# A change to a kernel

A Trainium2 kernel in raw Bass. Each change is traced through the code before it is run; then its result is given, and at the end why.

## The inputs

From the reference program:

~~~python
kernel_name = 'mk_gnn_ffn_d1_gnn_r32_990c88'
~~~

The reference program's inputs, by name, type and shape:

~~~text
x: float32 [3125, 256]
src: int32 [50000]
dst: int32 [50000]
L0_gnn_Wq: float32 [256, 256]
L0_gnn_bq: float32 [256]
L0_gnn_Wk: float32 [256, 256]
L0_gnn_bk: float32 [256]
L0_gnn_Wv: float32 [256, 256]
L0_gnn_bv: float32 [256]
L0_gnn_Wo: float32 [256, 256]
L0_gnn_bo: float32 [256]
L0_gnn_W1: float32 [256, 512]
L0_gnn_b1: float32 [512]
L0_gnn_W2: float32 [512, 256]
L0_gnn_b2: float32 [256]
L0_gnn_bn1_g: float32 [256]
L0_gnn_bn1_b: float32 [256]
L0_gnn_bn2_g: float32 [256]
L0_gnn_bn2_b: float32 [256]
L0_ffn_router_w1: float32 [256, 128]
L0_ffn_router_b1: float32 [128]
L0_ffn_router_w2: float32 [128, 6]
L0_ffn_router_b2: float32 [6]
L0_ffn_expert_w1: float32 [6, 256, 256]
L0_ffn_expert_b1: float32 [6, 256]
L0_ffn_expert_w2: float32 [6, 256, 256]
L0_ffn_expert_b2: float32 [6, 256]
L0_ffn_expert_w3: float32 [6, 256, 256]
L0_ffn_expert_b3: float32 [6, 256]
~~~

## The kernel

This version passes the check below. Parts that the changes do not touch are left out, as marked.

~~~python
from contextlib import ExitStack
import concourse.bass as bass
from concourse import mybir
F32 = mybir.dt.float32
BF16 = mybir.dt.bfloat16
I32 = mybir.dt.int32
ALU = mybir.AluOpType
ACT = mybir.ActivationFunctionType
X = mybir.AxisListType.X
P = 128
N = 3125
D = 256
DC = D // P
HEADS = 8
HD = D // HEADS
E = 50000
NT = -(-N // P)
NTAIL = N - (NT - 1) * P
ET = -(-E // P)
ETAIL = E - (ET - 1) * P
SB = 16
BATCHES = -(-(ET + NT - 1) // SB)
STEPS = BATCHES * SB
TC = 98
TCH = -(-ET // TC)
CP = STEPS // 4
CCH = STEPS // CP
ROW = D + HEADS
AGG = ROW + 2 * HEADS
# ... lines 30 to 37 stand in the diff
NEG_SLOPE = 0.2
NC = 448
NCH = -(-N // NC)
NCT = N - (NCH - 1) * NC
FF = 512
FC = FF // P
NEXP = 6
RH = 128
def bcast(ap, shape):
    return ap.to_broadcast(shape)
def in_pairs(eng, n, body, peel=1):
    for j in range(min(2 * peel, n)):
        body(j, j % 2)
    if n // 2 > peel:
        with eng.Fori(peel, n // 2) as i:
            body(i * 2, 0)
            body(i * 2 + 1, 1)
    if n % 2 and n > 2 * peel:
        body(n - 1, 0)
class Alloc:
    def __init__(self, nc, ctx, phase):
        self.nc, self.ctx, self.phase = nc, ctx, phase
    def sb(self, name, shape, dt=F32):
        return self.ctx.enter_context(self.nc.sbuf_tensor(f"{self.phase}_{name}", shape, dt))
    def ps(self, name, shape, dt=F32):
        return self.ctx.enter_context(self.nc.psum_tensor(f"{self.phase}_{name}", shape, dt))
    def sem(self, name):
        return self.ctx.enter_context(self.nc.semaphore(f"{self.phase}_{name}"))
def apart(eng, passed):
    eng.sem_inc(passed, 1)
class Chain:
    def __init__(self, eng, sem):
        self.eng, self.sem, self.n = eng, sem, 0
    def link(self, ins):
        self.mark(ins)
        self.join()
    def mark(self, ins):
        ins.then_inc(self.sem, 1)
        self.n = self.n + 1
    def join(self):
        self.eng.wait_ge(self.sem, self.n)
def project_nodes(nc, a, io, keep):
    xnT, sTab, ident = keep["xnT"], keep["sTab"], keep["ident"]
    xN = a.sb("x_rows", [P, NT, D])
    wqkv = a.sb("wqkv", [P, DC, 3 * D])
# ... lines 83 to 91 left out
    psT = [a.ps(f"psT{i}", [P, 512]) for i in range(2)]
    psQKV = [a.ps(f"psQKV{i}", [P, 1024]) for i in range(2)]
# ... lines 94 to 111 left out
    def _(sp):
# ... lines 113 to 118 left out
        def store_row(j, k):
            sp.wait_ge(row_ready, j + 1)
            sp.dma_start(io["table"][bass.ds(j * P, P), :], qkv[:, k, 2 * D:]).then_inc(row_out[k], 16)
# ... lines 122 to 125 left out
    def _(pool):
        nc.gpsimd.memset(ident[:], 0.0).then_inc(id0, 1)
        pool.wait_ge(id0, 1)
        nc.gpsimd.affine_select(out=ident[:], in_=ident[:], compare_op=ALU.not_equal, fill=1.0, base=0,
                                pattern=[[-1, P]], channel_multiplier=1).then_inc(id_ready, 1)
        def keep_xnT(j, k):
            pool.wait_ge(xnT_ready, j + 1)
            apart(pool, go)
            nc.gpsimd.tensor_copy(xnT[:, :, bass.ds(j * P, P)],
# ... lines 135 to 137 left out
    def _(act):
# ... lines 139 to 144 left out
        def evacuate(j, k):
# ... lines 146 to 149 left out
            nc.scalar.copy(xnT_ring[:, k, :], psT[k][:, 0:D]).then_inc(xnT_ready, 1)
        in_pairs(act, NT, evacuate)
    @block.vector
    def _(dve):
        c = Chain(dve, chain)
        nc.vector.memset(xN[:, NT - 1, :], 0.0).then_inc(x_pad, 1)
        c.mark(nc.vector.memset(sTab[:, NT, :], 0.0))
# ... lines 157 to 160 left out
        c.join()
        for j in range(NT):
            c.mark(nc.vector.bn_aggr(meanvar[:, j, :], stats[:, j, :]))
        c.join()
        nc.vector.tensor_scalar(rstd[:], meanvar[:, :, 1], EPS, None, ALU.add).then_inc(var_ready, 1)
# ... lines 166 to 168 left out
        base = c.n
        def normalize(j, k):
            if not isinstance(j, int) or j >= 2:
                dve.wait_ge(xnT_done, j - 1)
            nc.vector.tensor_scalar(xn[:, k, :], xN[:, bass.ds(j, 1), :].rearrange("p a d -> p (a d)"), meanvar[:, bass.ds(j, 1), 0],
                                    rstd[:, bass.ds(j, 1)], ALU.subtract, ALU.mult).then_inc(xn_ready, 1)
        def heads(j, k):
            c.n = base + 4 * j
# ... lines 177 to 179 left out
            c.link(nc.vector.tensor_tensor(qkv[:, k, 0:3 * D], psQKV[k][:, 0:3 * D], bias[:], ALU.add))
            c.link(nc.vector.tensor_tensor(qk[:, k, :], qkv[:, k, 0:D], qkv[:, k, D:2 * D], ALU.mult))
            s = qkv[:, k, 3 * D:]
            c.link(nc.vector.tensor_reduce(s, qk[:, k, :].rearrange("p (h c) -> p h c", h=HEADS), X, ALU.add))
            c.link(nc.vector.tensor_scalar(s, s, float(HD) ** -0.5, None, ALU.mult))
            nc.vector.tensor_tensor(sTab[:, bass.ds(j, 1), :].rearrange("p a h -> p (a h)"), s, s, ALU.max).then_inc(row_ready, 1)
# ... lines 186 to 195 left out
        def transpose(j, k):
            pe.wait_ge(xn_ready, j + 1)
            if not isinstance(j, int) or j >= 2:
                pe.wait_ge(xnT_ready, j - 1)
            for c in range(DC):
                last = nc.tensor.transpose(psT[k][:, c * P:(c + 1) * P], xn[:, k, c * P:(c + 1) * P], ident[:])
            last.then_inc(xnT_done, 1)
# ... lines 203 to 217 left out
def plan_steps(nc, a, io, keep, plan):
# ... lines 219 to 240 left out
    dstB = a.sb("dst_over_heads", [P, 2, SB, HEADS])
# ... lines 242 to 247 left out
    eyeT = a.sb("eyeT", [P, SB, SB])
    psCount = a.ps("psCount", [P, 512])
    psSel = [a.ps(f"psSel{i}", [P, 512]) for i in range(5)]
    psDT = [a.ps(f"psDT{i}", [P, 512]) for i in range(2)]
# ... lines 252 to 280 left out
    def _(pool):
        nc.gpsimd.iota(tileI[:], pattern=[[TC, TCH]], base=0, channel_multiplier=1).then_inc(iotas, 1)
        nc.gpsimd.iota(stepI[:], pattern=[[1, STEPS]], base=0, channel_multiplier=0).then_inc(iotas, 1)
        nc.gpsimd.iota(iotaI[:], pattern=[[1, P]], base=0, channel_multiplier=0).then_inc(iotas, 1)
        nc.gpsimd.memset(eyeT[:], 0.0).then_inc(iotas, 1)
        pool.wait_ge(iotas, 4)
        nc.gpsimd.affine_select(out=eyeT[:], in_=eyeT[:], compare_op=ALU.not_equal, fill=1.0, base=0,
                                pattern=[[1, SB], [-1, SB]], channel_multiplier=0).then_inc(iotas, 1)
    def copy_back(act, b):
# ... lines 290 to 292 left out
        nc.scalar.copy(dstTs[:, b % 2, :], psDT[b % 2][:, 0:P]).then_inc(dT_copied, 1)
    @block.scalar
    def _(act):
        act.wait_ge(dst_ready, 1)
        for b in range(BATCHES):
# ... lines 298 to 300 left out
            nc.scalar.copy(dstB[:, k, :, :], bcast(dst[:, b * SB:(b + 1) * SB].unsqueeze(2), [P, SB, HEADS])).then_inc(dstB_ready, 1)
# ... lines 302 to 305 left out
    def _(dve):
# ... lines 307 to 319 left out
        c.join()
        c.mark(nc.vector.tensor_scalar(bound[:], stepF[:], float(P), float(P), ALU.mult, ALU.add))
# ... lines 322 to 327 left out
        c.link(nc.vector.scalar_tensor_tensor(firstKey[:], tileF[:], float(P), dstF[:, :, 0], ALU.mult, ALU.add))
# ... lines 329 to 331 left out
        c.link(nc.vector.tensor_scalar(tp[:], psCount[:, 0:STEPS], -1.0, 0.0, ALU.add, ALU.max))
        for k in range(TCH):
            c.mark(nc.vector.tensor_scalar(sel[:, k, :], tp[0:TC, :], tileF[:, k:k + 1], None, ALU.is_equal))
        c.join()
        nc.vector.tensor_tensor(wp[:], stepF[:], tp[:], ALU.subtract).then_inc(sel_ready, 1)
# ... lines 337 to 345 left out
        c.link(nc.vector.tensor_tensor(rel[:], dst[:], wp128[:], ALU.subtract))
        c.mark(nc.vector.tensor_copy(plan["rel16"][:], rel[:]))
        c.link(nc.vector.tensor_tensor(t1[:], dst[:], prev[:], ALU.is_equal))
        c.mark(nc.vector.scalar_tensor_tensor(plan["relHome"][:], t1[:], -1e6, rel[:], ALU.mult, ALU.add))
# ... lines 350 to 352 left out
        c.link(nc.vector.tensor_tensor(rel[:], prev[:], wp128[:], ALU.subtract))
        c.link(nc.vector.scalar_tensor_tensor(t2[:], rel[:], 0.0, t1[:], ALU.is_ge, ALU.mult))
        c.link(nc.vector.scalar_tensor_tensor(t1[:], rel[:], float(P), t2[:], ALU.is_lt, ALU.mult))
        c.link(nc.vector.scalar_tensor_tensor(t2[:], prev[:], 1.0, t1[:], ALU.add, ALU.mult))
        c.mark(nc.vector.tensor_scalar(plan["target"][:], t2[:], -1.0, None, ALU.add))
        c.join()
        c.mark(nc.vector.tensor_copy(plan["eye"][:], eyeT[:]))
        for b in range(BATCHES):
            k = b % 2
            dve.wait_ge(dT_copied, b + 1)
            c.link(nc.vector.tensor_tensor(t1[:, 0:P - 1], dstTs[:, k, 1:P], dstTs[:, k, 0:P - 1], ALU.not_equal))
            c.mark(nc.vector.tensor_scalar(plan["edgeBack"][:, b, P - 1:0:-1], t1[:, 0:P - 1], -BIG, None, ALU.mult))
            nc.vector.tensor_scalar(plan["edge"][:, b, 1:P], t1[:, 0:P - 1], -BIG, None, ALU.mult).then_inc(edge_ready, 1)
            dve.wait_ge(edge_ready, b + 1)
    @block.tensor
    def _(pe):
        pe.wait_ge(key_ready, TCH)
        for k in range(TCH):
            last = nc.tensor.matmul(psCount[:, 0:STEPS], ones[:], started[:, k, :], start=(k == 0), stop=(k == TCH - 1))
        last.then_inc(counted, 1)
        pe.wait_ge(sel_ready, 1)
        for n, rows in enumerate((srcF[:], dstF[:, :, 0:P], dstF[:, :, 1:P + 1], prevB[:], firstB[:])):
            for k in range(TCH):
                last = nc.tensor.matmul(psSel[n][:, 0:STEPS], rows[:, k, :], sel[:, k, :], start=(k == 0), stop=(k == TCH - 1))
            last.then_inc(selected, 1)
        for b in range(BATCHES):
            pe.wait_ge(dstB_ready, b + 1)
            if b >= 2:
                pe.wait_ge(dT_copied, b - 1)
            nc.tensor.transpose(psDT[b % 2][:, 0:P], dstB[:, b % 2, :, :].rearrange("p s h -> p (s h)"), ident[:]).then_inc(dT_done, 1)
def load_dense_weights(nc, sp, sem, io, wts):
    for name, key in (("Wo", "wo"), ("W1", "w1"), ("W2", "w2"), ("router_w1", "rw1")):
        sp.dma_start(wts[key][:], io[name].rearrange("(c p) n -> p c n", p=P)).then_inc(sem, 16)
    sp.dma_start(wts["rw2"][:], io["router_w2"]).then_inc(sem, 16)
    sp.dma_start(wts["rb2"][:], io["router_b2"].partition_broadcast(P)).then_inc(sem, 16)
    sp.dma_start(wts["eb3"][:], io["expert_b3"]).then_inc(sem, 16)
    with nc.allow_non_contiguous_dma(reason="columns of biases"):
        for name, key in (("bo", "bo"), ("b1", "b1"), ("b2", "b2"), ("bn1_g", "g1"), ("bn1_b", "c1"), ("bn2_g", "g2"), ("bn2_b", "c2")):
            sp.dma_start(wts[key][:], io[name].rearrange("(c p) -> p c", p=P)).then_inc(sem, 16)
        sp.dma_start(wts["rb1"][:], io["router_b1"].rearrange("(p c) -> p c", c=1)).then_inc(sem, 16)
        for name, key in (("expert_b1", "eb1"), ("expert_b2", "eb2")):
            for e in range(NEXP):
                sp.dma_start(wts[key][:, e, :], io[name][e, :].rearrange("(c p) -> p c", p=P)).then_inc(sem, 16)
def run_steps(nc, a, io, keep, plan, home, wts):
    ident, sTab = keep["ident"], keep["sTab"]
# ... lines 398 to 404 stand in the diff
    ssT = a.sb("ssT", [P, P])
    sd = a.sb("sd", [P, SB, HEADS])
    fwd = a.sb("fwd", [P, P])
    bwd = a.sb("bwd", [P, P])
    runT = a.sb("runT", [P, P])
    al = a.sb("al", [P, SB, HEADS])
    am = a.sb("am", [P, SB, HEADS])
    at = a.sb("at", [P, SB, HEADS])
# ... lines 413 to 422 stand in the diff
    weights_in = a.sem("weights_in")
    slots_ready = a.sem("slots_ready")
    go = a.sem("pool_passed")
    start = a.sem("start")
    hot_ready = a.sem("hot_ready")
    hotT_done = a.sem("hotT_done")
    hotT_ready = a.sem("hotT_ready")
    sd_done = a.sem("sd_done")
    sd_ready = a.sem("sd_ready")
    ss_ready = a.sem("ss_ready")
    ssT_done = a.sem("ssT_done")
    ssT_ready = a.sem("ssT_ready")
    runT_ready = a.sem("runT_ready")
    run_done = a.sem("run_done")
    arg_ready = a.sem("arg_ready")
    exp_ready = a.sem("exp_ready")
    eye_ready = a.sem("eye_ready")
    msg_ready = a.sem("msg_ready")
    home_done = a.sem("home_done")
    agg_done = a.sem("agg_done")
    home_added = a.sem("home_added")
    carry_copied = a.sem("carry_copied")
    carry_out = [a.sem(f"carry_out{i}") for i in range(RING)]
    chain = a.sem("dve_chain")
    block = a.ctx.enter_context(nc.Block())
    def past(b, first=1):
        return not isinstance(b, int) or b >= first
    def more(b, n):
        return not isinstance(b, int) or b + n < BATCHES
    def in_rounds(eng, body):
        for b in range(RING):
            body(b, b % RING, b // RING)
        with eng.Fori(1, BATCHES // RING) as i:
            for k in range(RING):
                body(i * RING + k, k, i)
        for b in range(BATCHES // RING * RING, BATCHES):
            body(b, b % RING, b // RING)
    def windows(engine, b, g):
        _, w = nc.values_load_multi_w_load_instructions(
            plan["windowI"][0:1, bass.ds(b * SB + g * G, G)], engines=[engine], min_val=0, max_val=NT,
            skip_runtime_bounds_check_because="a step minus its tile is a window")
        return w
    @block.gpsimd
    def _(pool):
        def batch(b, k, r):
            if past(b, RING):
                pool.wait_ge(agg_done, b * SB - RING * SB + G)
                apart(pool, go)
            nc.gpsimd.tensor_copy(srcS[:, k, :], plan["srcI"][:, bass.ds(b * SB, SB)]).then_inc(slots_ready, 1)
            pool.wait_ge(slots_ready, b + 1)
            apart(pool, go)
            for s in range(SB):
                if past(b, RING) and s and s % G == 0:
                    pool.wait_ge(agg_done, b * SB - RING * SB + s + G)
                    apart(pool, go)
                pool.indirect_dma_start(rows[k][:, s, 0:ROW], None, io["table"],
                                        bass.IndirectOffsetOnAxis(srcS[:, k, s:s + 1], 0)).then_inc(gathered[k][s // G], 16)
        in_rounds(pool, batch)
    @block.sync
    def _(sp):
        load_dense_weights(nc, sp, weights_in, io, wts)
        def store_carry(b, k, r):
            sp.wait_ge(carry_copied, b + 1)
            sp.dma_start(io["carries"][bass.ds(b * SB, SB), :], carrySb[:, k, :]).then_inc(carry_out[k], 16)
        in_rounds(sp, store_carry)
        for k in range(RING):
            sp.wait_ge(carry_out[k], 16 * len(range(k, BATCHES, RING)))
        sp.wait_ge(weights_in, 16 * (15 + 2 * NEXP))
    @block.scalar
    def _(act):
        def copy_scores(x, k, r):
            for g in range(NG):
                act.wait_ge(gathered[k][g], r * (16 * G) + 16 * G)
            if past(x):
                act.wait_ge(arg_ready, x)
            nc.scalar.copy(ss[:], rows[k][:, :, D:ROW]).then_inc(ss_ready, 1)
        def copy_scores_T(x):
            act.wait_ge(ssT_done, x + 1)
            nc.scalar.copy(ssT[:], psS[:]).then_inc(ssT_ready, 1)
        def copy_hot(x, g):
# ... lines 503 to 512 stand in the diff
        def prepare(x, k, r):
            copy_hot(x, 0)
            copy_hot(x, 1)
            copy_scores(x, k, r)
# ... lines 517 to 523 stand in the diff
                prepare(b + 1, (k + 1) % RING, r + (k + 1) // RING)
            act.wait_ge(agg_done, b * SB + SB)
            if past(b, RING):
                act.wait_ge(carry_out[k], r * 16)
            nc.scalar.copy(carrySb[:, k, :], psCarry[0:SB, 0:AGG]).then_inc(carry_copied, 1)
        prepare(0, 0, 0)
        in_rounds(act, batch)
    LINKS = 8
    @block.vector
# ... lines 533 to 539 stand in the diff
            dve.wait_ge(home_done, n + 1)
            if past(b) or s:
                dve.wait_ge(home_added, n)
            h = home[:, bass.ds(w, 1), :].rearrange("p a d -> p (a d)")
            nc.vector.tensor_tensor(h, h, psHome[(k * SB + s) % BANKS][:, 0:HOME], ALU.add).then_inc(home_added, 1)
        def one_hot(x, g):
            if past(x):
                dve.wait_ge(hotT_done, x * NG + g + 1 - NG)
            nc.vector.tensor_tensor(hot16[:, g, :, :], bcast(plan["iota16"][:].unsqueeze(1), [P, G, P]),
                                    bcast(plan["rel16"][:, bass.ds(x * SB + g * G, G)].unsqueeze(2), [P, G, P]),
                                    ALU.is_equal).then_inc(hot_ready, 1)
        def run_maxima(x):
            c.n = base + x * LINKS
            dve.wait_ge(ssT_ready, x + 1)
            edge = plan["edge"][:, bass.ds(x, 1), :].rearrange("p a e -> p (a e)")
            back = plan["edgeBack"][:, bass.ds(x, 1), :].rearrange("p a e -> p (a e)")
            c.mark(nc.vector.tensor_tensor_scan(fwd[:], edge, ssT[:], -BIG, ALU.add, ALU.max))
            c.link(nc.vector.tensor_tensor_scan(bwd[:, ::-1], back, ssT[:, ::-1], -BIG, ALU.add, ALU.max))
# ... lines 558 to 577 stand in the diff
                                    bcast(plan["isCarry"][:, bass.ds(x * SB, SB)].unsqueeze(2), [P, SB, SB]),
                                    ALU.mult).then_inc(eye_ready, 1)
        def home_one_hot(b, g):
            if past(b) or g >= 2:
                dve.wait_ge(agg_done, b * SB + g * G - G)
            nc.vector.tensor_tensor(hotHome[:, g % 2, :, :], bcast(plan["iota"][:].unsqueeze(1), [P, G, P]),
                                    bcast(plan["relHome"][:, bass.ds(b * SB + g * G, G)].unsqueeze(2), [P, G, P]),
                                    ALU.is_equal).then_inc(msg_ready, 1)
        def messages(b, k, g):
            if g == 0:
                dve.wait_ge(exp_ready, b + 1)
            v = rows[k][:, g * G:g * G + G, 0:D].rearrange("p s (h c) -> p s h c", h=HEADS)
            ex = bcast(rows[k][:, g * G:g * G + G, D:ROW].unsqueeze(3), [P, G, HEADS, HD])
            nc.vector.tensor_tensor(v, v, ex, ALU.mult).then_inc(msg_ready, 1)
        def batch(b, k, r):
            x, kx = b + 1, (k + 1) % RING
            w = windows(mybir.EngineType.DVE, b, 0)
            home_one_hot(b, 1)
            add_home(b, k, 0, w[0])
            messages(b, k, 1)
            add_home(b, k, 1, w[1])
            if more(b, 1):
                one_hot(x, 2)
            add_home(b, k, 2, w[2])
            if more(b, 1):
                one_hot(x, 3)
            add_home(b, k, 3, w[3])
            home_one_hot(b, 2)
            w = windows(mybir.EngineType.DVE, b, 1)
            add_home(b, k, 4, w[0])
            messages(b, k, 2)
            add_home(b, k, 5, w[1])
            if more(b, 1):
                run_maxima(x)
            add_home(b, k, 6, w[2])
# ... lines 613 to 628 stand in the diff
                messages(x, kx, 0)
            add_home(b, k, 14, w[2])
            if more(b, 2):
                one_hot(b + 2, 0)
            add_home(b, k, 15, w[3])
            if more(b, 2):
                one_hot(b + 2, 1)
# ... lines 636 to 642 stand in the diff
        messages(0, 0, 0)
        one_hot(1, 0)
        one_hot(1, 1)
        in_rounds(dve, batch)
    @block.tensor
    def _(pe):
        def transpose_scores(x):
            pe.wait_ge(ss_ready, x + 1)
            if past(x):
                pe.wait_ge(arg_ready, x)
            nc.tensor.transpose(psS[:], ss[:].rearrange("p s h -> p (s h)"), ident[:]).then_inc(ssT_done, 1)
        def transpose_hot(x, g):
            pe.wait_ge(hot_ready, x * NG + g + 1)
# ... lines 656 to 662 stand in the diff
            pe.wait_ge(hotT_ready, x * NG + g + 1)
            if g == 0 and past(x):
# ... lines 665 to 671 stand in the diff
            nc.tensor.transpose(psS[:], runT[:], ident[:]).then_inc(run_done, 1)
        def sum_steps(b, k, first, last):
            if first % G == 0:
                pe.wait_ge(msg_ready, b * NG * 2 + first // G * 2 + 2)
            for s in range(first, last):
                n = b * SB + s
                if past(b) or s >= BANKS:
                    pe.wait_ge(home_added, n + 1 - BANKS)
                nc.tensor.matmul(psHome[(k * SB + s) % BANKS][:, 0:AGG], hotHome[:, s // G % 2, s % G, :], rows[k][:, s, :],
                                 start=True, stop=True).then_inc(home_done, 1)
                if s == 0:
                    pe.wait_ge(eye_ready, b + 1)
                    if past(b):
                        pe.wait_ge(carry_copied, b)
                nc.tensor.matmul(psCarry[0:SB, 0:AGG], carryEye[:, k, s, :], rows[k][:, s, :],
                                 start=(s == 0), stop=(s == SB - 1)).then_inc(agg_done, 1)
        def batch(b, k, r):
            x = b + 1
            if not more(b, 1):
# ... lines 691 to 701 stand in the diff
            look_up(x, 1)
            transpose_hot(x, 3)
            sum_steps(b, k, 6, 8)
            look_up(x, 2)
            sum_steps(b, k, 8, 10)
            look_up(x, 3)
# ... lines 708 to 714 stand in the diff
        look_up(0, 0)
        transpose_hot(0, 2)
        look_up(0, 1)
        transpose_hot(0, 3)
        look_up(0, 2)
        look_up(0, 3)
        transpose_back(0)
        in_rounds(pe, batch)
MC = 4
W = MC * P
CHUNKS = -(-NT // MC)
LASTT = NT - (CHUNKS - 1) * MC
LASTN = N - (CHUNKS - 1) * W
def in_chunks(eng, body):
    full = CHUNKS - 1
    for m in range(2):
        body(m, m % 2, MC, W)
    with eng.Fori(1, full // 2) as i:
        body(i * 2, 0, MC, W)
        body(i * 2 + 1, 1, MC, W)
    body(full, full % 2, LASTT, LASTN)
def later(m, first):
    return not isinstance(m, int) or m >= first
def merge_attention(nc, a, io, keep, home, target, wts):
    ident, sTab, xnT = keep["ident"], keep["sTab"], keep["xnT"]
    cr = a.sb("carry_rows", [CP, CCH, AGG])
    vself = a.sb("vself", [P, NT, D])
    merged = a.sb("carry_sums", [P, NT, HOME])
    edge = a.sb("carry_edge", [HEADS, STEPS])
    back = a.sb("carry_edge_back", [HEADS, STEPS])
    mT = a.sb("carry_maxT", [HEADS, STEPS])
    fwd = a.sb("carry_fwd", [HEADS, STEPS])
    bwd = a.sb("carry_bwd", [HEADS, STEPS])
    run = a.sb("carry_run", [HEADS, STEPS])
    lastRow = a.sb("lastRow", [1, STEPS])
    one = a.sb("one", [1, 1])
    targetP = a.sb("targetP", [CP, CCH])
    lastP = a.sb("lastP", [CP, CCH])
    startI = a.sb("startI", [CP, NT], I32)
    startF = a.sb("startF", [CP, NT])
    iotaI = a.sb("iotaI", [P, P], I32)
    iota = a.sb("iotaM", [P, P])
    relC = a.sb("relC", [CP, NT, CCH])
    c1 = a.sb("c1", [CP, CCH, HEADS])
    c2 = a.sb("c2", [CP, CCH, HEADS])
# ... lines 760 to 772 left out
    psA = a.ps("psA", [P, 512])
    psB = a.ps("psB", [P, 512])
    psC = [a.ps(f"psC{i}", [P, 512]) for i in range(2)]
    psT = [a.ps(f"psAT{i}", [P, 512]) for i in range(2)]
    psO = [a.ps(f"psO{i}", [P, 512]) for i in range(2)]
# ... lines 778 to 808 left out
    def _(pool):
        nc.gpsimd.iota(startI[:], pattern=[[P, NT]], base=0, channel_multiplier=0).then_inc(iotas, 1)
        nc.gpsimd.iota(iotaI[:], pattern=[[1, P]], base=0, channel_multiplier=0).then_inc(iotas, 1)
        pool.wait_ge(v_in, 16)
        pool.wait_ge(scales_ready, 3)
        def self_part(m, k, tiles, nodes):
# ... lines 815 to 817 left out
            nc.gpsimd.tensor_tensor(selfp[:, k, 0:tiles, :].rearrange("p j (h c) -> p j h c", h=HEADS),
                                    vself[:, bass.ds(m * MC, tiles), :].rearrange("p j (h c) -> p j h c", h=HEADS),
                                    bcast(ex[2][:, bass.ds(m * MC, tiles), :].unsqueeze(3), [P, tiles, HEADS, HD]),
# ... lines 821 to 823 left out
    def _(act):
        act.wait_ge(cT_done, 1)
        nc.scalar.copy(mT[:], psA[0:HEADS, 0:STEPS]).then_inc(cT_ready, 1)
        act.wait_ge(carg_ready, 1)
        nc.scalar.activation(c3[:], c4[:], ACT.Exp).then_inc(cexp_ready, 1)
        def keep_sum(j, k):
            act.wait_ge(sum_done, j + 1)
            apart(act, go)
            nc.scalar.copy(merged[:, bass.ds(j, 1), :].rearrange("p a d -> p (a d)"), psC[k][:, 0:HOME]).then_inc(sum_kept, 1)
# ... lines 833 to 836 left out
        def evacuate(m, k, tiles, nodes):
            for c in range(DC):
# ... lines 839 to 841 left out
                nc.scalar.copy(attnT[:, k, c, 0:tiles * P], psT[c][:, 0:tiles * P]).then_inc(aT_ready, 1)
        in_chunks(act, evacuate)
    @block.tensor
    def _(pe):
        pe.wait_ge(loads, 16)
        for c in range(CCH):
            last = nc.tensor.transpose(psA[0:HEADS, c * CP:(c + 1) * CP], cr[:, c, ROW:ROW + HEADS], ident[0:CP, 0:CP])
# ... lines 849 to 883 left out
    def _(dve):
# ... lines 885 to 897 left out
        c.mark(nc.vector.tensor_tensor_scan(fwd[:], edge[:], mT[:], -BIG, ALU.add, ALU.max))
        c.link(nc.vector.tensor_tensor_scan(bwd[:, ::-1], back[:], mT[:, ::-1], -BIG, ALU.add, ALU.max))
# ... lines 900 to 904 left out
        c.mark(nc.vector.tensor_tensor(relC[:], bcast(targetP[:].unsqueeze(1), [CP, NT, CCH]),
                                       bcast(startF[:].unsqueeze(2), [CP, NT, CCH]), ALU.subtract))
        crun = psB[0:CP, 0:CCH * HEADS].rearrange("p (c h) -> p c h", h=HEADS)
        cmax, csd = cr[:, :, ROW:ROW + HEADS], cr[:, :, ROW + HEADS:AGG]
        c.mark(nc.vector.tensor_tensor(c1[:], cmax, csd, ALU.add))
        c.link(nc.vector.tensor_tensor(c2[:], crun, csd, ALU.add))
        c.mark(nc.vector.scalar_tensor_tensor(c3[:], c1[:], NEG_SLOPE, c1[:], ALU.mult, ALU.max))
        c.link(nc.vector.scalar_tensor_tensor(c4[:], c2[:], NEG_SLOPE, c2[:], ALU.mult, ALU.max))
        c.link(nc.vector.tensor_tensor(cmax, crun, bcast(lastP[:].unsqueeze(2), [CP, CCH, HEADS]), ALU.mult))
        nc.vector.tensor_tensor(c4[:], c3[:], c4[:], ALU.subtract).then_inc(carg_ready, 1)
# ... lines 915 to 917 left out
        nc.vector.tensor_tensor(cr[:, :, D:ROW], cr[:, :, D:ROW], c3[:], ALU.mult).then_inc(rows_ready, 1)
        def one_hot(j, k):
            if not isinstance(j, int) or j >= 2:
                dve.wait_ge(sum_done, j - 1)
            nc.vector.tensor_tensor(hotC[:, k, :, :], bcast(iota[0:CP, :].unsqueeze(1), [CP, CCH, P]),
                                    bcast(relC[:, bass.ds(j, 1), :].rearrange("p a c -> p (a c)").unsqueeze(2), [CP, CCH, P]),
                                    ALU.is_equal).then_inc(hot_ready, 1)
        in_pairs(dve, NT, one_hot)
        sd = sTab[:, 0:NT, :]
        dve.wait_ge(sum_kept, NT)
        for n, t in enumerate((home[:, 0:NT, :], merged[:])):
            c.link(nc.vector.tensor_scalar(tmp[:], t[:, :, D:ROW], 0.5, -BIG, ALU.is_lt, ALU.mult))
            c.link(nc.vector.tensor_tensor(tmp[:], tmp[:], t[:, :, ROW:HOME], ALU.add))
            c.link(nc.vector.tensor_tensor(tmp[:], tmp[:], sd, ALU.add))
            c.link(nc.vector.scalar_tensor_tensor(al[n][:], tmp[:], NEG_SLOPE, tmp[:], ALU.mult, ALU.max))
        c.link(nc.vector.tensor_scalar(tmp[:], sd, 2.0, None, ALU.mult))
        c.link(nc.vector.scalar_tensor_tensor(al[2][:], tmp[:], NEG_SLOPE, tmp[:], ALU.mult, ALU.max))
        c.link(nc.vector.tensor_tensor(mx[:], al[0][:], al[1][:], ALU.max))
        c.link(nc.vector.tensor_tensor(mx[:], mx[:], al[2][:], ALU.max))
        for n in range(3):
            nc.vector.tensor_tensor(al[n][:], al[n][:], mx[:], ALU.subtract).then_inc(arg_ready, 1)
        dve.wait_ge(exp_ready, 3)
        c.mark(nc.vector.tensor_tensor(den[:], home[:, 0:NT, D:ROW], ex[0][:], ALU.mult))
        c.link(nc.vector.tensor_tensor(mx[:], merged[:, :, D:ROW], ex[1][:], ALU.mult))
        c.link(nc.vector.tensor_tensor(den[:], den[:], mx[:], ALU.add))
        c.link(nc.vector.tensor_tensor(den[:], den[:], ex[2][:], ALU.add))
# ... lines 944 to 947 left out
        base = c.n
        LINKS = 3 + DC
        def combine(m, k, tiles, nodes):
            c.n = base + m * LINKS
            t = bass.ds(m * MC, tiles)
# ... lines 953 to 956 left out
            c.mark(nc.vector.tensor_tensor(heads(out), heads(home[:, t, 0:D]), bcast(ex[0][:, t, :].unsqueeze(3), [P, tiles, HEADS, HD]), ALU.mult))
            c.link(nc.vector.tensor_tensor(heads(other), heads(merged[:, t, 0:D]), bcast(ex[1][:, t, :].unsqueeze(3), [P, tiles, HEADS, HD]), ALU.mult))
            c.link(nc.vector.tensor_tensor(out, out, other, ALU.add))
            dve.wait_ge(self_ready, m + 1)
            nc.vector.tensor_tensor(out, out, selfp[:, k, 0:tiles, :], ALU.add).then_inc(attn_ready, 1)
        def residual(m, k, tiles, nodes):
            c.n = base + m * LINKS + 3
            for o in range(DC):
                dve.wait_ge(proj_done, m * DC + o + 1)
                h = xnT[:, o, bass.ds(m * W, tiles * P)]
                nc.vector.scalar_tensor_tensor(h, psO[o][:, 0:tiles * P], wts["bo"][:, o:o + 1], h, ALU.add, ALU.add).then_inc(resid_done, 1)
                dve.wait_ge(resid_done, m * DC + o + 1)
                apart(dve, passed)
                c.link(nc.vector.bn_stats(stats[:, o, bass.ds(m, 1), :].rearrange("p a s -> p (a s)"), xnT[:, o, bass.ds(m * W, nodes)]))
# ... lines 971 to 974 left out
def batch_norm_scale(nc, c, dve, act_sems, stats, norm, gain, shift):
# ... lines 976 to 978 left out
    c.join()
    nc.vector.tensor_scalar(norm["var"][:], norm["mv"][:, :, 1], EPS, None, ALU.add).then_inc(var_ready, 1)
# ... lines 981 to 984 left out
    c.link(nc.vector.tensor_tensor(norm["shift"][:], shift, norm["var"][:], ALU.subtract))
def feed_forward(nc, a, io, keep, wts):
# ... lines 987 to 991 left out
    psF = [a.ps(f"psF{i}", [P, 512]) for i in range(4)]
    psY = [a.ps(f"psY{i}", [P, 512]) for i in range(4)]
# ... lines 994 to 1029 left out
    def _(pe):
        def up(m, k, tiles, nodes):
            pe.wait_ge(h_ready, m + 1)
            for f in range(FC):
                if later(m, 1):
                    pe.wait_ge(relu_done, m * FC + f + 1 - FC)
                for c in range(DC):
                    last = nc.tensor.matmul(psF[f][:, 0:nodes], wts["w1"][:, c, f * P:(f + 1) * P],
                                            xnT[:, c, bass.ds(m * W, nodes)], start=(c == 0), stop=(c == DC - 1))
                last.then_inc(ff_done, 1)
        def down(m, k, tiles, nodes):
            for o in range(DC):
                if later(m, 2):
                    pe.wait_ge(y_added, m * DC + o + 1 - 2 * DC)
                for f in range(FC):
                    if o == 0:
                        pe.wait_ge(relu_done, m * FC + f + 1)
                    last = nc.tensor.matmul(psY[2 * k + o][:, 0:nodes], wts["w2"][:, f, o * P:(o + 1) * P],
# ... lines 1048 to 1054 left out
    def _(dve):
        c = Chain(dve, chain)
        batch_norm_scale(nc, c, dve, (var_ready, std_ready), wts["stats1"], norm, wts["g1"][:], wts["c1"][:])
        base = c.n
        def normalize(m, k, tiles, nodes):
            for o in range(DC):
                h = xnT[:, o, bass.ds(m * W, nodes)]
                last = nc.vector.tensor_scalar(h, h, norm["scale"][:, o:o + 1], norm["shift"][:, o:o + 1], ALU.mult, ALU.add)
            last.then_inc(h_ready, 1)
        in_chunks(dve, normalize)
        def add(m, k, tiles, nodes):
            for o in range(DC):
                dve.wait_ge(y_done, m * DC + o + 1)
                h = xnT[:, o, bass.ds(m * W, nodes)]
                nc.vector.scalar_tensor_tensor(h, psY[2 * k + o][:, 0:nodes], wts["b2"][:, o:o + 1], h, ALU.add, ALU.add).then_inc(y_added, 1)
                dve.wait_ge(y_added, m * DC + o + 1)
                apart(dve, passed)
                last = nc.vector.bn_stats(wts["stats2"][:, o, bass.ds(m, 1), :].rearrange("p a s -> p (a s)"), h)
        in_chunks(dve, add)
def route_and_mix(nc, a, io, keep, wts):
# ... lines 1075 to 1104 left out
    psT = [a.ps(f"psX{i}", [P, 512]) for i in range(2)]
    psR = a.ps("psR", [P, 512])
    psL = a.ps("psL", [P, 512])
    psH = [a.ps(f"psH{i}", [P, 512]) for i in range(2)]
    psE = [a.ps(f"psE{i}", [P, 512]) for i in range(2)]
# ... lines 1110 to 1143 left out
    def _(sp):
        def store(m, k, tiles, nodes):
            if tiles == MC:
                sp.wait_ge(e_added, (m + 1) * STORES * HALVES)
                sp.dma_start(io["out"][bass.ds(m * W, W), :].rearrange("(j p) d -> p j d", p=P), xN[:, bass.ds(m * MC, MC), :]).then_inc(out_done, 16)
# ... lines 1149 to 1154 left out
    def _(pool):
        nc.gpsimd.iota(iotaI[:], pattern=[[1, NEXP]], base=0, channel_multiplier=0).then_inc(iotas, 1)
# ... lines 1157 to 1167 left out
    def _(act):
# ... lines 1169 to 1173 left out
        def copy_x2T(x, k, tiles, nodes):
            for c in range(DC):
# ... lines 1176 to 1178 left out
                nc.scalar.copy(x2T[:, k, c, 0:tiles * P], psT[c][:, 0:tiles * P]).then_inc(x2T_ready, 1)
# ... lines 1180 to 1188 left out
        def copy_gate(x, k, tiles, nodes):
            act.wait_ge(gT_done, x + 1)
            nc.scalar.copy(gateT[:, k, 0:tiles * P], psR[0:NEXP, 0:tiles * P]).then_inc(gT_ready, 1)
# ... lines 1192 to 1293 left out
    def _(dve):
# ... lines 1295 to 1299 left out
        base = c.n
        NORM_LINKS = HALVES + 2 * MC + 1
        GATE_LINKS = 9 + 4 * MC
        LINKS = NORM_LINKS + GATE_LINKS
        def add_y(x, k, tiles, nodes):
            if later(x, 2):
                dve.wait_ge(yT_done, x - 1)
            for o in range(DC):
                last = nc.vector.tensor_scalar(y[:, k, o, 0:tiles * P], xnT[:, o, bass.ds(x * W, tiles * P)], norm["scale"][:, o:o + 1],
                                               norm["shift"][:, o:o + 1], ALU.mult, ALU.add)
            last.then_inc(y_ready, 1)
        def layer_norm(x, k, tiles, nodes):
            c.n = base + x * LINKS
            dve.wait_ge(yT_done, x + 1)
            for b in range(halves(tiles)):
                w = min(2, tiles - 2 * b)
                v = xN[:, bass.ds(x * MC + 2 * b, w), :].rearrange("p j d -> p (j d)")
                c.mark(nc.vector.tensor_tensor(v, v, psT[b][:, 0:w * D], ALU.add))
            c.join()
            apart(dve, passed)
            for j in range(tiles):
                c.mark(nc.vector.bn_stats(st[:, k, j, :], xN[:, bass.ds(x * MC + j, 1), :].rearrange("p a d -> p (a d)")))
            c.join()
# ... lines 1323 to 1325 left out
            c.join()
            nc.vector.tensor_scalar(va[:, k, 0:tiles], mv[:, k, 0:tiles, 1], EPS, None, ALU.add).then_inc(lnvar_ready, 1)
# ... lines 1328 to 1331 left out
            for j in range(tiles):
                last = nc.vector.tensor_scalar(x2[:, k, j, :], xN[:, bass.ds(x * MC + j, 1), :].rearrange("p a d -> p (a d)"), mv[:, k, j, 0:1],
                                               rs[:, k, j:j + 1], ALU.subtract, ALU.mult)
            last.then_inc(x2_ready, 1)
            assert tiles < MC or not isinstance(x, int) or c.n == base + x * LINKS + NORM_LINKS
        def softmax(x, k, tiles, nodes):
            c.n = base + x * LINKS + (NORM_LINKS if tiles == MC else halves(tiles) + 2 * tiles + 1)
# ... lines 1339 to 1341 left out
            c.link(nc.vector.tensor_tensor(L, psL[:, 0:tiles * 8].rearrange("p (j e) -> p j e", e=8)[:, :, 0:NEXP], bcast(wts["rb2"][:].unsqueeze(1), [P, tiles, NEXP]), ALU.add))
            c.link(nc.vector.tensor_reduce(red[:, 0:tiles], L, X, ALU.max))
            nc.vector.tensor_tensor(L, L, r3, ALU.subtract).then_inc(larg_ready, 1)
            dve.wait_ge(lexp_ready, x + 1)
            c.link(nc.vector.tensor_reduce(red[:, 0:tiles], le[:, 0:tiles, 0:NEXP], X, ALU.add))
# ... lines 1347 to 1351 left out
            c.join()
# ... lines 1353 to 1355 left out
            c.join()
            nc.vector.tensor_tensor(dw[:, 0:tiles], top[:, 0:tiles, 1], top[:, 0:tiles, 0], ALU.subtract).then_inc(warg_ready, 1)
            c.mark(nc.vector.tensor_copy(topf[:, 0:tiles, 0:2], topi[:, 0:tiles, 0:2]))
            dve.wait_ge(wexp_ready, x + 1)
            c.link(nc.vector.tensor_scalar(w1[:, 0:tiles], ew[:, 0:tiles], 1.0, None, ALU.add))
# ... lines 1361 to 1363 left out
            c.join()
# ... lines 1365 to 1367 left out
            c.join()
            nc.vector.tensor_tensor(gate[:, k, 0:tiles, :], gate[:, k, 0:tiles, :], hit[:, 0:tiles, :], ALU.add).then_inc(gate_ready, 1)
            assert tiles < MC or not isinstance(x, int) or c.n == base + x * LINKS + LINKS, c.n
        def add_group(m, k, tiles, group):
            for b in range(halves(tiles)):
                seq = m * STORES * HALVES + group * halves(tiles) + b
                dve.wait_ge(e_done, seq + 1)
                if group == 0:
                    w = min(2, tiles - 2 * b)
                    x = xN[:, bass.ds(m * MC + 2 * b, w), :].rearrange("p j d -> p (j d)")
                    nc.vector.tensor_tensor(x, x, psE[b][:, 0:w * D], ALU.add).then_inc(e_added, 1)
                    continue
                dve.wait_ge(e_added, seq + 1 - halves(tiles))
                for j in range(2 * b, min(2 * b + 2, tiles)):
                    x = xN[:, bass.ds(m * MC + j, 1), :].rearrange("p a d -> p (a d)")
                    last = nc.vector.scalar_tensor_tensor(x, psE[b][:, (j % 2) * D:(j % 2 + 1) * D], gate[:, k, j, group - 1:group], x, ALU.mult, ALU.add)
# ... lines 1384 to 1398 left out
def build(nc, io):
    with ExitStack() as ctx:
        a = Alloc(nc, ctx, "all")
        io["table"] = nc.dram_tensor("node_table", [NT * P, ROW], F32, kind="Internal").ap()
        io["carries"] = nc.dram_tensor("carries", [STEPS, AGG], F32, kind="Internal").ap()
        keep = dict(xnT=a.sb("xnT", [P, DC, NT * P]), sTab=a.sb("sTab", [P, NT + 1, HEADS]), ident=a.sb("ident", [P, P]))
        wts = dict(wo=a.sb("wo", [P, DC, D]), w1=a.sb("w1", [P, DC, FF]), w2=a.sb("w2", [P, FC, D]),
# ... lines 1406 to 1412 left out
        with ExitStack() as edges:
            b = Alloc(nc, edges, "edges")
            home = b.sb("home", [P, NT + 1, HOME])
            target = b.sb("target", [P, STEPS])
            with ExitStack() as steps:
                b = Alloc(nc, steps, "plan")
                plan = dict(srcI=b.sb("step_srcI", [P, STEPS], I32), windowI=b.sb("windowI", [1, STEPS], I32),
# ... lines 1420 to 1422 left out
                            iota=b.sb("iota", [P, P]), iota16=b.sb("iota16", [P, P], BF16), eye=b.sb("eye", [P, SB, SB]))
                with ExitStack() as phase:
                    plan_steps(nc, Alloc(nc, phase, "planning"), io, keep, plan)
                with ExitStack() as phase:
                    run_steps(nc, Alloc(nc, phase, "steps"), io, keep, plan, home, wts)
            with ExitStack() as phase:
                merge_attention(nc, Alloc(nc, phase, "merge"), io, keep, home, target, wts)
# ... lines 1430 to 1455 left out
~~~

## The check

Each version is built for the chip and then run in the instruction-level simulator with its race detector on. The run must end, and the outputs must be finite and agree with the reference within bounds. A version can fail by a data race, a semaphore race, a deadlock, NaN or inf, wrong values, a read of memory that it has not written, or a refusal by the build. The simulator fills memory that was never written with NaN and refuses most reads of bytes that still belong to an earlier tile.

## Change 1, to the kernel above

~~~diff
--- before.py
+++ after.py
@@ -30,8 +30,9 @@
 HOME = ROW + HEADS
 G = 4
 NG = SB // G
+PARTS = 3
 RING = 3
-BANKS = 3
+BANKS = 4
 BIG = 1e30
 FAR = 65536.0
 EPS = 1e-5
@@ -398,7 +399,9 @@
     rows = [a.sb(f"rows{i}", [P, SB, AGG]) for i in range(RING)]
     srcS = a.sb("src_slots", [P, RING, SB], I32)
     hot16 = a.sb("hot16", [P, NG, G, P], BF16)
-    hotT = a.sb("hotT", [P, 2, G, P])
+    hotT = a.sb("hotT", [P, 2, G, P], BF16)
+    sParts = a.sb("s_parts", [P, NT + 1, PARTS, HEADS], BF16)
+    sRest = a.sb("s_rest", [P, NT + 1, HEADS])
     hotHome = a.sb("hotHome", [P, 2, G, P])
     carryEye = a.sb("carryEye", [P, RING, SB, SB])
     ss = a.sb("ss", [P, SB, HEADS])
@@ -413,10 +416,10 @@
     ar = a.sb("ar", [P, SB, HEADS])
     carrySb = a.sb("carrySb", [SB, RING, AGG])
     ident16 = a.sb("ident16", [P, P], BF16)
-    psHot = [a.ps(f"psHot{i}", [P, G, P], BF16) for i in range(2)]
+    psHot = a.ps("psHot", [P, 2, G, P], BF16)
     psS = a.ps("psS", [P, P])
     psM = psS[:].rearrange("p (s h) -> p s h", h=HEADS)
-    psD = a.ps("psD", [P, SB, HEADS])
+    psD = a.ps("psD", [P, SB, PARTS * HEADS])
     psHome = [a.ps(f"psHome{i}", [P, 512]) for i in range(BANKS)]
     psCarry = a.ps("psCarry", [P, 512])
     gathered = [[a.sem(f"gathered{i}_{g}") for g in range(NG)] for i in range(RING)]
@@ -503,10 +506,7 @@
             act.wait_ge(hotT_done, x * NG + g + 1)
             if past(x) or g >= 2:
                 act.wait_ge(sd_done, x * NG + g - 1)
-            nc.scalar.copy(hotT[:, g % 2, :, :], psHot[g % 2][:]).then_inc(hotT_ready, 1)
-        def copy_sd(x):
-            act.wait_ge(sd_done, x * NG + NG)
-            nc.scalar.copy(sd[:], psD[:]).then_inc(sd_ready, 1)
+            nc.scalar.copy(hotT[:, g % 2, :, :], psHot[:, g % 2, :, :]).then_inc(hotT_ready, 1)
         def exponent(x, k):
             act.wait_ge(arg_ready, x + 1)
             nc.scalar.activation(rows[k][:, :, D:ROW], ar[:], ACT.Exp).then_inc(exp_ready, 1)
@@ -517,7 +517,6 @@
             copy_scores_T(x)
             copy_hot(x, 2)
             copy_hot(x, 3)
-            copy_sd(x)
             exponent(x, k)
         def batch(b, k, r):
             if more(b, 1):
@@ -533,7 +532,12 @@
     def _(dve):
         c = Chain(dve, chain)
         nc.vector.tensor_copy(ident16[:], ident[:]).then_inc(start, 1)
-        c.link(nc.vector.memset(home[:], 0.0))
+        c.mark(nc.vector.memset(home[:], 0.0))
+        c.link(nc.vector.tensor_copy(sParts[:, :, 0, :], sTab[:]))
+        c.link(nc.vector.tensor_tensor(sRest[:], sTab[:], sParts[:, :, 0, :], ALU.subtract))
+        c.link(nc.vector.tensor_copy(sParts[:, :, 1, :], sRest[:]))
+        c.link(nc.vector.tensor_tensor(sRest[:], sRest[:], sParts[:, :, 1, :], ALU.subtract))
+        nc.vector.tensor_copy(sParts[:, :, 2, :], sRest[:]).then_inc(start, 1)
         base = c.n
         def add_home(b, k, s, w):
             n = b * SB + s
@@ -558,20 +562,29 @@
             if past(x):
                 dve.wait_ge(run_done, x)
             nc.vector.tensor_tensor(runT[:], fwd[:], bwd[:], ALU.max).then_inc(runT_ready, 1)
-        def exponents(x, k):
+        def dst_scores(x):
+            dve.wait_ge(sd_done, x * NG + NG)
+            nc.vector.tensor_reduce(sd[:], psD[:].rearrange("p s (t h) -> p s h t", t=PARTS), X, ALU.add).then_inc(sd_ready, 1)
+        def edge_scores(x):
             c.n = base + x * LINKS + 2
             dve.wait_ge(sd_ready, x + 1)
             dve.wait_ge(ss_ready, x + 1)
             if past(x):
                 dve.wait_ge(exp_ready, x)
-            c.link(nc.vector.tensor_tensor(at[:], ss[:], sd[:], ALU.add))
+            c.mark(nc.vector.tensor_tensor(at[:], ss[:], sd[:], ALU.add))
             dve.wait_ge(run_done, x + 1)
+            c.mark(nc.vector.tensor_tensor(am[:], psM, sd[:], ALU.add))
+        def leaky_scores(x, k):
+            c.n = base + x * LINKS + 4
+            c.join()
             c.mark(nc.vector.scalar_tensor_tensor(al[:], at[:], NEG_SLOPE, at[:], ALU.mult, ALU.max))
-            c.link(nc.vector.tensor_tensor(am[:], psM, sd[:], ALU.add))
-            c.link(nc.vector.scalar_tensor_tensor(am[:], am[:], NEG_SLOPE, am[:], ALU.mult, ALU.max))
+            c.mark(nc.vector.scalar_tensor_tensor(am[:], am[:], NEG_SLOPE, am[:], ALU.mult, ALU.max))
             last = bcast(plan["isLast"][:, bass.ds(x * SB, SB)].unsqueeze(2), [P, SB, HEADS])
             c.mark(nc.vector.tensor_tensor(rows[k][:, :, ROW:ROW + HEADS], psM, last, ALU.mult))
-            c.link(nc.vector.tensor_tensor(rows[k][:, :, ROW + HEADS:], sd[:], last, ALU.mult))
+            c.mark(nc.vector.tensor_tensor(rows[k][:, :, ROW + HEADS:], sd[:], last, ALU.mult))
+        def exponents(x):
+            c.n = base + x * LINKS + 8
+            c.join()
             nc.vector.tensor_tensor(ar[:], al[:], am[:], ALU.subtract).then_inc(arg_ready, 1)
         def carry_masks(x, k):
             nc.vector.tensor_tensor(carryEye[:, k, :, :], plan["eye"][:],
@@ -613,16 +626,22 @@
             home_one_hot(b, 3)
             w2 = windows(mybir.EngineType.DVE, b, 2)
             add_home(b, k, 7, w[3])
+            add_home(b, k, 8, w2[0])
             messages(b, k, 3)
-            for s in range(G):
-                add_home(b, k, 8 + s, w2[s])
+            add_home(b, k, 9, w2[1])
             if more(b, 1):
-                exponents(x, kx)
+                dst_scores(x)
+            add_home(b, k, 10, w2[2])
+            if more(b, 1):
+                edge_scores(x)
+            add_home(b, k, 11, w2[3])
+            if more(b, 1):
+                leaky_scores(x, kx)
             w = windows(mybir.EngineType.DVE, b, 3)
-            if more(b, 1):
-                carry_masks(x, kx)
             add_home(b, k, 12, w[0])
             if more(b, 1):
+                exponents(x)
+                carry_masks(x, kx)
                 home_one_hot(x, 0)
             add_home(b, k, 13, w[1])
             if more(b, 1):
@@ -636,7 +655,10 @@
         for g in range(NG):
             one_hot(0, g)
         run_maxima(0)
-        exponents(0, 0)
+        dst_scores(0)
+        edge_scores(0)
+        leaky_scores(0, 0)
+        exponents(0)
         assert c.n == base + LINKS
         carry_masks(0, 0)
         home_one_hot(0, 0)
@@ -656,7 +678,7 @@
             if past(x) or g >= 2:
                 pe.wait_ge(hotT_ready, x * NG + g - 1)
             for s in range(G):
-                last = nc.tensor.transpose(psHot[g % 2][:, s, :], hot16[:, g, s, :], ident16[:])
+                last = nc.tensor.transpose(psHot[:, g % 2, s, :], hot16[:, g, s, :], ident16[:])
             last.then_inc(hotT_done, 1)
         def look_up(x, g):
             w = windows(mybir.EngineType.PE, x, g)
@@ -665,7 +687,7 @@
                 pe.wait_ge(sd_ready, x)
             for s in range(g * G, g * G + G):
                 last = nc.tensor.matmul(psD[:, s, :], hotT[:, g % 2, s % G, :],
-                                        sTab[:, bass.ds(w[s % G], 1), :].rearrange("p a h -> p (a h)"), start=True, stop=True)
+                                        sParts[:, bass.ds(w[s % G], 1), :, :].rearrange("p a t h -> p (a t h)"), start=True, stop=True)
             last.then_inc(sd_done, 1)
         def transpose_back(x):
             pe.wait_ge(runT_ready, x + 1)
@@ -691,11 +713,11 @@
                 for g in range(NG):
                     sum_steps(b, k, g * G, g * G + G)
                 return
+            sum_steps(b, k, 0, 2)
             transpose_hot(x, 0)
-            transpose_hot(x, 1)
-            sum_steps(b, k, 0, 2)
             transpose_scores(x)
             sum_steps(b, k, 2, 4)
+            transpose_hot(x, 1)
             look_up(x, 0)
             transpose_hot(x, 2)
             sum_steps(b, k, 4, 6)
@@ -708,7 +730,7 @@
             transpose_back(x)
             sum_steps(b, k, 10, 12)
             sum_steps(b, k, 12, 16)
-        pe.wait_ge(start, 1)
+        pe.wait_ge(start, 2)
         transpose_hot(0, 0)
         transpose_hot(0, 1)
         transpose_scores(0)
~~~

### Trace

1. Diff, in order.
   - Constants: `PARTS = 3` is added and `BANKS` goes from 3 to 4.
   - SBUF: `hotT` becomes BF16; `sParts` and `sRest` are new.
   - PSUM: the two `psHot` tensors become one `[P, 2, G, P]` BF16 tensor; `psD` widens to 24 columns per step.
   - ScalarE: `copy_hot` reads the merged `psHot`; `copy_sd` and its call are removed.
   - VectorE start: `home` memset becomes a mark, a three-way BF16 split of `sTab` is added, and `start` gets a second increment.
   - VectorE scores: `exponents` is split into `dst_scores`, `edge_scores`, `leaky_scores` and `exponents`; its batch and prologue order changes, and `messages(b, k, 3)` and the carry mask move.
   - TensorE: transposes target the merged `psHot`, `look_up` uses `sParts`, the batch moves `transpose_hot(x, 0)` and `(x, 1)`, and the prologue waits `start` for 2.

2. Does PSUM still fit? `psHot` is 2·4·128·2 = 2048 bytes, one full bank. `psS` is 512 bytes, `psD` 16·24·4 = 1536 bytes, `psHome` four full banks, `psCarry` one. With each in its own bank that makes 1+1+1+4+1 = 8, the number available per partition in the Trainium skill's PSUM page. It fits.

3. SBUF change: `hotT` falls from 4096 to 2048 bytes per partition. `sParts` adds 26·3·8·2 = 1248 and `sRest` 26·8·4 = 832. Net growth is 32 bytes, which is small.

4. Who writes `sParts` before `look_up` reads it? Part 0 comes from `sTab`; `sRest` gets the remainder; part 1 and a second remainder follow, each through `c.link`. The final copy increments `start` to 2, and TensorE opens with `pe.wait_ge(start, 2)`. Parts 0 and 1 were joined before part 2 was issued. The three BF16 parts are summed by `tensor_reduce` into an fp32 `sd`, so about 24 mantissa bits survive. Operands of `look_up` are BF16 against BF16, with 24 output columns. Closed.

5. Chain count per batch: `run_maxima` adds a mark and a link, giving 2. `edge_scores` starts at `base + x * LINKS + 2` and adds two marks, giving 4. `leaky_scores` starts at 4, joins, and adds four marks, giving 8. `exponents` starts at 8 and joins. `LINKS = 8` and the prologue assert agree. `sd` is overwritten by the next `dst_scores` only after that join, so its last readers have finished.

6. With `BANKS = 4`, is the home bank reused safely? `(k * SB + s) % 4` equals `s % 4`, and successive steps rotate through all four. The matmul waits `home_added, n + 1 - BANKS`; for n = 4 that is 1, meaning step 0 was added. Closed by that line.

7. Removing `copy_sd` takes ScalarE's wait `sd_done, x * NG + NG` with it. `dst_scores` now has this same wait and increments `sd_ready`; `look_up` waits `sd_ready, x` at group 0 before writing `psD` again. VectorE reads one PSUM input there. Nothing is lost.

8. Can one bank hold both `psHot` halves? In the prologue TensorE runs `transpose_hot(0, 0)` and `transpose_hot(0, 1)`. The second waits `hot_ready` 2 only, since its `hotT_ready` wait is skipped for x = 0, g = 1. ScalarE's `copy_hot(0, 0)` starts at `hotT_done` 1. A TensorE write to half 1 and a ScalarE read of half 0 can therefore overlap in the same bank and quadrants. The Trainium skill's PSUM page calls for ordering by bank and quadrant, even for disjoint columns. This is unordered, and whether it overlaps depends on the one-hot's pace against the copy's. It is a possible fault.

9. Now the TensorE batch order at b = 0, x = 1. The new order is `sum_steps(b, k, 0, 2)`, `transpose_hot(x, 0)`, `transpose_scores(x)`, `sum_steps(b, k, 2, 4)`, `transpose_hot(x, 1)`. What does each await? After the prologue `hotT_done` is 4. `transpose_hot(1, 0)` waits `hot_ready` 5 and `hotT_ready` 3; VectorE's prologue issues `one_hot(1, 0)`, so it runs and `hotT_done` becomes 5.

10. Next on the queue is `transpose_scores(1)`: `pe.wait_ge(ss_ready, x + 1)`, that is 2. The only increment is in ScalarE's `copy_scores`, which gave 1 for x = 0. The second must come from `prepare(1, 1, 0)`. Does that reach `copy_scores`? Its printed order is `copy_hot(x, 0)`, `copy_hot(x, 1)`, `copy_scores(x, k, r)`, and the diff leaves these lines alone.

11. `copy_hot(1, 0)` waits `hotT_done` 5, which is met. `copy_hot(1, 1)` waits `act.wait_ge(hotT_done, x * NG + g + 1)`, that is 6. The sixth increment is from `transpose_hot(1, 1)`, which now stands on TensorE behind `transpose_scores(1)`. TensorE waits for `ss_ready` 2 from ScalarE; ScalarE waits for `hotT_done` 6 from TensorE. Each engine's waits block its later instructions, and the skill's reordering on TensorE concerns weight loads only, not matmuls.

12. Could another engine supply either value? `hotT_done` is incremented only in `transpose_hot`, `ss_ready` only in `copy_scores`. No printed line elsewhere increments them. Before the change both hot transposes preceded `transpose_scores`, so the sixth increment came first. The cycle is closed at the first batch with no dependence on timing.

13. The remaining moves: `messages(b, k, 3)` now follows `add_home(b, k, 8, ...)`, while step 8 needs `msg_ready` 6, reached by `messages(b, k, 2)`; no cycle there. `dst_scores` precedes `add_home` 10, and `look_up(x, 3)` precedes `sum_steps(b, k, 10, 12)`, so that order is consistent.

14. Weighing: the bank overlap in step 8 lies earlier in program order but rests on timing and on how it is detected. The circular wait in step 11 occurs on every schedule in the first batch. The forecast is a hang with TensorE at `transpose_scores(1)` and ScalarE at `copy_hot(1, 1)`; a reported bank conflict in `psHot` is the second possibility.

Verdict before the run: it deadlocks (chance of passing: 3 in 100).

### Result

The version failed with a data race.

~~~text
PsumBankConflict: PSUM bank conflict (core 0): Activation READ(steps_psHot) and the earlier PE WRITE(steps_psHot) both use PSUM bank 0, partitions 0-31, and nothing orders them: the earlier instruction is PE instruction #208 and engine Activation is only synchronized with PE instructions through #204.
Prior Instruction I-3983 :  PE Matmult out=[dt.bfloat16@steps_psHot_set+896:[[1024, 128], [1, 128]]] in=[dt.bfloat16@steps_ident16_set:[[128, 128], [1, 128]], dt.bfloat16@steps_hot16_set+896:[[2048, 128], [1, 128]]] start_tensor_calc=True stop_tensor_calc=True is_transpose=True tile_size=(128, 128) tile_position=(0, 0)  update:S[steps_hotT_done]++1
Current Instruction I-1562 : ACT TensorCopy wait:S[steps_hotT_done]>=1 out=[dt.bfloat16@steps_hotT_set:[[1024, 128], [1, 512]]] in=[dt.bfloat16@steps_psHot_set:[[1024, 128], [1, 512]]]  update:S[steps_hotT_ready]++1
~~~

## Trying a fix

Step 8 found it: PE #208 writes `psHot` half 1 (offset 896) while Activation, synchronized only through #204 by `hotT_done` 1, reads half 0. Merging `psHot` requires alternating writes and reads. Steps 10 and 11's cycle remains behind it, so `copy_scores` must precede `copy_hot(x, 1)`.

~~~diff
--- before.py
+++ after.py
@@ -513,6 +513,6 @@
         def prepare(x, k, r):
             copy_hot(x, 0)
+            copy_scores(x, k, r)
             copy_hot(x, 1)
-            copy_scores(x, k, r)
             copy_scores_T(x)
             copy_hot(x, 2)
@@ -676,6 +676,6 @@
         def transpose_hot(x, g):
             pe.wait_ge(hot_ready, x * NG + g + 1)
-            if past(x) or g >= 2:
-                pe.wait_ge(hotT_ready, x * NG + g - 1)
+            if past(x) or g >= 1:
+                pe.wait_ge(hotT_ready, x * NG + g)
             for s in range(G):
                 last = nc.tensor.transpose(psHot[:, g % 2, s, :], hot16[:, g, s, :], ident16[:])
~~~

Every `transpose_hot` now waits for all earlier copies out of the shared bank, so the next write follows the previous read. `transpose_scores(x)` needs only `copy_hot(x, 0)` and `copy_scores`, both ahead of the copy that needs `transpose_hot(x, 1)`. The stricter count could create a cycle, but `copy_hot(x, 2)` needs only `look_up(x, 0)` and `copy_hot(x, 3)` only `look_up(x, 1)`, both already passed. Eight PSUM banks remain; a hidden hazard elsewhere is the residual risk. Chance of passing: 88 in 100.

The patched version passed the check.

The run confirms that the two hunks together pass, but tests neither alone; the patched version was not run on a chip. The bank conflict is cured by giving up the overlap of one half's transposes with the other half's copy; `BANKS = 4`, the merge and the new TensorE batch order stay. The forecast's "needs only" is too narrow: `transpose_scores(x)` also waits `arg_ready, x` from x = 1, and `copy_hot` also waits `hotT_done`. Its "must precede" holds only while the new TensorE order is kept: by the printed waits, `transpose_hot(x, 1)` put back ahead of `transpose_scores(x)` would break the cycle as well.

## Why change 1 failed

The rule that decides the case comes from the message and the Trainium skill's PSUM page: two engines' accesses to one bank and 32-partition quadrant need an order, even at disjoint columns. Before the change the halves were separate tensors, likely in separate banks, so waits for the same half sufficed. Where the accesses overlap in time on a chip, the page reports an error with wrong read data; this kernel's own overlap was not run on a chip.

The trace in hindsight. Step 8 found the very pair, then called it "a possible fault" whose overlap "depends on the one-hot's pace against the copy's". That was the error: the check asks whether anything orders the accesses, not whether they happen to coincide, and the printed waits leave them unordered on every schedule. Step 14 repeated the error by ranking the hang first, although the pair stands in the prologue, ahead of the batch where TensorE reaches `transpose_scores(1)`.

The cycle of step 11 still follows from the printed waits. It was not reached, since the conflict stopped the version first. The patched version does not have it, because `copy_scores` stands before `copy_hot(x, 1)`; no run tested the cycle alone.

Step 2 counted eight banks and closed on space alone; the same merge it accepted is what put both halves in one bank.

To carry over. When a double buffer in PSUM is merged into one bank, recheck every semaphore wait that protected only its own half: TensorE writing one half and ScalarE reading the other now need an order. A missing order in the prologue is reported ahead of a hang in the first batch.
